# A change to a kernel

A Trainium2 kernel in raw Bass. Each change is traced through the code before it is run; then its result is given, and at the end why.

## The inputs

The reference program's inputs, by name, type and shape:

~~~text
x: float32 [3125, 32]
src: int32 [100000]
dst: int32 [100000]
edge_attr_4: float32 [100000, 4]
L0_gnn_W1: float32 [64, 64]
L0_gnn_b1: float32 [64]
L0_gnn_W2: float32 [64, 128]
L0_gnn_b2: float32 [128]
L0_gnn_W3: float32 [128, 64]
L0_gnn_b3: float32 [64]
L0_gnn_W4: float32 [64, 32]
L0_gnn_b4: float32 [32]
L2_gnn_weight: float32 [32, 32]
L2_gnn_bias: float32 [32]
L3_gnn_Wl1: float32 [32, 256]
L3_gnn_Wr1: float32 [32, 256]
L3_gnn_att1: float32 [8, 32]
L3_gnn_b1: float32 [32]
L3_gnn_g1: float32 [32]
L3_gnn_be1: float32 [32]
L3_gnn_Wl2: float32 [32, 256]
L3_gnn_Wr2: float32 [32, 256]
L3_gnn_att2: float32 [8, 32]
L3_gnn_b2: float32 [32]
L3_gnn_g2: float32 [32]
L3_gnn_be2: float32 [32]
L3_gnn_Wl3: float32 [32, 256]
L3_gnn_Wr3: float32 [32, 256]
L3_gnn_att3: float32 [8, 32]
L3_gnn_b3: float32 [32]
L3_gnn_g3: float32 [32]
L3_gnn_be3: float32 [32]
~~~

## The kernel

This version passes the check below. Parts that the changes do not touch are left out, as marked.

~~~python
from contextlib import ExitStack
import numpy as np
import concourse.bass as bass
from concourse import mybir
ALU = mybir.AluOpType
ACT = mybir.ActivationFunctionType
AX = mybir.AxisListType
F32 = mybir.dt.float32
# ... lines 9 to 14 stand in the diff
E = 100000
W = -(-N // P)
LAST = N - (W - 1) * P
BLOCK = 256
BLOCKS = -(-E // BLOCK)
STEPS = -(-(BLOCKS + W - 1) // 8) * 8
SLOTS = 2 * STEPS
G = SLOTS // 8
HALF = G // 2
ROWS = 4
NO_NODE = 8191
HID = 64
H = 8
HC = H * C
LAYERS = 3
PIECES = 16
PIECE = 4
CHUNK = PIECES * PIECE
CHUNKS = SLOTS // CHUNK
Q = SLOTS // PIECES
LAG = 10
TAIL = G - 8
# ... lines 37 to 49 left out
HK = C + 1
PC = H * HK
NT = -(-(W * P) // 512)
YT = -(-2 * W // 4)
QUADS = -(-W // 4)
TURNS = [x for i in range(2) for x in [("row", 2 * i, 0), ("window", i, 0), ("row", 2 * i, 1), ("row", 2 * i, 2), ("window", i, 1),
                                       ("row", 2 * i + 1, 0), ("row", 2 * i + 1, 1), ("window", i, 2), ("row", 2 * i + 1, 2)]]
SMALL_COPIES = [[(P, 0, 512), (P, 512, 512), (P, 1024, 512), (HID, 1536, P)], [(P, 0, 512), (P, 512, 2 * P), (C, 768, P)]]
assert G % 4 == 0 and SLOTS % CHUNK == 0 and Q % 4 == 0 and G == 8 * CHUNKS
def build(nc, x, edge_blocks, L0, W_gcn, b_gcn, gat, out):
    with ExitStack() as ctx:
        def sb(name, shape, dt=F32):
            return ctx.enter_context(nc.sbuf_tensor(name, shape, dt))
        def sem(name):
            return ctx.enter_context(nc.semaphore(name))
        ps = ctx.enter_context(nc.psum_tensor("ps", [P, 8, 512], F32))
        table = nc.dram_tensor("table", [W * P, TAB], F32).ap()
        turned_dram = nc.dram_tensor("turned_dram", [G, P, 8 * P], BF16).ap()
# ... lines 68 to 73 stand in the diff
        T2 = sb("T2", [P, W, C])
        nodecol = sb("nodecol", [P, 12, W])
        acc = sb("acc", [P, W, 272])
# ... lines 77 to 83 stand in the diff
        packed2 = sb("packed2", [1, G], I32)
# ... lines 85 to 91 stand in the diff
        lanes = sb("lanes", [P, FOLD])
        below = sb("below", [P, 4])
        xT = sb("xT", [P, 2, 512])
        ident = sb("ident", [P, P])
        identb = sb("identb", [P, P], BF16)
        iota = sb("iota", [P, P])
        ones = sb("ones", [P, P])
        w1 = sb("w1", [P, P])
        w2 = sb("w2", [P, 2, P])
        w3 = sb("w3", [P, HID])
        w4 = sb("w4", [P, C])
        bcol = sb("bcol", [P, 2])
        b3row = sb("b3row", [P, HID])
        b4row = sb("b4row", [P, C])
        wg = sb("wg", [P, C])
        bgrow = sb("bgrow", [P, C])
        wcat = [sb(f"wcat{l}", [P, 2, ZC]) for l in range(LAYERS)]
        wsum = [sb(f"wsum{l}", [P, ZC]) for l in range(LAYERS)]
# ... lines 110 to 143 left out
        hotf = hot[:, :, :, :].rearrange("p b j n -> p (b j n)")
# ... lines 145 to 159 left out
        o0, o1, o2 = region0[:, :], region1[:, :], region2[:, :]
        spreads = [t.rearrange("p (q r h) -> p q r h", q=Q, r=PIECES) for t in (o0, accf[:, 0:SLOTS * H])]
        blocks_i = o1[:, 0:4 * 1024].bitcast(I32).rearrange("p (g r) -> p g r", g=4)
        blocks_f = o2[:, 0:4 * 1024].rearrange("p (g r) -> p g r", g=4)
        dstf = o1[:, 0:SLOTS]
        prevf = o1[:, SLOTS:2 * SLOTS]
        signs = accf[:, 4800:4800 + 1024]
        src = o1[:, 4 * 1024 + 2 * SLOTS:4 * 1024 + 3 * SLOTS]
        nodeslots = o1[:, 4 * 1024:4 * 1024 + 2 * SLOTS].rearrange("p (k s) -> p k s", k=2)
# ... lines 169 to 171 left out
        srchot = o1[:, 0:8 * (P + W)].bitcast(BF16).rearrange("p (r j c) -> p r j c", r=2, j=8)
        gone = o2[:, 4 * 1024:4 * 1024 + SLOTS]
        last = o2[:, 4 * 1024 + SLOTS:4 * 1024 + 2 * SLOTS]
        sltmp = xT[:, :, :].rearrange("p a b -> p (a b)")[:, 0:SLOTS]
# ... lines 176 to 185 left out
        one0 = o1[:, 2064:2064 + 4 * C].rearrange("p (b c) -> p b c", b=4)
        dline = [o1[:, 2560 + 512 * k:2560 + 512 * (k + 1)].bitcast(F16) for k in range(2)]
# ... lines 188 to 191 left out
        rows4 = [rows[:, 0, :, :], rows[:, 1, :, :]] + [o0[:, 5120 + 640 * k:5120 + 640 * (k + 1)].rearrange(
            "p (j c) -> p j c", j=8) for k in range(2)]
        parts4 = [r.rearrange("p j c -> p (j c)").bitcast(BF16).rearrange("p (j c) -> p j c", j=8) for r in rows4]
        dhot = [o2[:, 1024 * k:1024 * (k + 1)].rearrange("p (j n) -> p j n", j=8) for k in range(2)]
        picked = [o2[:, 2048 + 1792 * k:2048 + 1792 * (k + 1)].rearrange("p (j g c) -> p j g c", j=8, g=GROUPS)
                  for k in range(2)]
        found32 = o2[:, 5632:5632 + 512].rearrange("p (b j c) -> p b j c", b=2, j=8)
        IOTA, DEG, GB, DB = 5, 7, 2, (4, 6)
        h1 = o1[:, 0:512]
        h2 = o1[:, 512:1536]
        h3 = o1[:, 1536:1536 + 8 * (HID + 1)].rearrange("p (j c) -> p j c", j=8)
        prodself = o0[:, 0:4 * HC].rearrange("p (w c) -> p w c", w=4)
        tabC = o0[:, 1024:1024 + W * 48].bitcast(BF16).rearrange("p (w c) -> p w c", w=W)
        cand = o0[:, 2224:2224 + GROUPS * C].rearrange("p (g c) -> p g c", g=GROUPS)
        bt1 = [o0[:, 2560 + 1024 * k:2560 + 1024 * (k + 1)].bitcast(BF16).rearrange("p (k n e) -> p k n e", k=FOLD, n=4)
               for k in range(2)]
        rline1 = [T2[:, :, :].rearrange("p w c -> p (w c)")[:, 64 + 256 * k:320 + 256 * k].bitcast(F16) for k in range(2)]
# ... lines 209 to 214 stand in the diff
        rz = [r.rearrange("p (k c) -> p k c", k=4) for r in (o2[:, 0:2048], o0[:, 4608:6656])]
        xs = o2[:, 2048:2048 + 2 * CHUNK * HK].rearrange("p (a n j c) -> p a n j c", a=2, n=8, j=8)
        endmax = o0[:, 512:1024]
        ysum = o2[:, 0:W * HC].rearrange("p (w k) -> p w k", w=W)
        yself = o1[:, 0:W * HC].rearrange("p (w k) -> p w k", w=W)
        yT = o0
        YC = accf[:, 0:QUADS * P]
        YJ = accf[:, QUADS * P:2 * QUADS * P]
        XT, Z, LG, PB, AG, MISC = 0, 1, 3, 4, 5, 7
        def sum_bank(k, side, i):
            return Z + i if k >= TAIL and side == 1 else AG + i
        x_in, x_zeroed, zeros_made = sem("x_in"), sem("x_zeroed"), sem("zeros_made")
        exp_asked, exp_done = sem("exp_asked"), sem("exp_done")
        weights_in, weights_zeroed = sem("weights_in"), sem("weights_zeroed")
        edges_in = sem("edges_in")
        wins_read = sem("wins_read")
        dst_floated, signs_summed = sem("dst_floated"), sem("signs_summed")
        wins_spread, wins_summed = sem("wins_spread"), sem("wins_summed")
        lasts_found, lasts_spread = sem("lasts_found"), sem("lasts_spread")
        consts_made = sem("consts_made")
        weights_made = sem("weights_made")
        counts_made = sem("counts_made")
        counts_summed = sem("counts_summed")
        steps_made = sem("steps_made")
        blocks_in = sem("blocks_in")
        blocks_floated = sem("blocks_floated")
        slots_turned = sem("slots_turned")
        slots_copied = sem("slots_copied")
        flags_spread = sem("flags_spread")
        flags_turned = sem("flags_turned")
        flags_copied = sem("flags_copied")
        table_ready = sem("table_ready")
# ... lines 247 to 253 stand in the diff
        r0_in = [sem(f"r0_in{b}") for b in range(2)]
        bt0_made, one0_read, one0_picked, one0_kept = sem("bt0_made"), sem("one0_read"), sem("one0_picked"), sem("one0_kept")
        x0_made, tab0_kept = sem("x0_made"), sem("tab0_kept")
        hot_stored = [sem(f"hot_stored{b}") for b in range(2)]
# ... lines 258 to 264 stand in the diff
        heads_made, tails_turned = sem("heads_made"), sem("tails_turned")
        carry_made, cols_turned = sem("carry_made"), sem("cols_turned")
        d_made, lasts_made, e_made = sem("d_made"), sem("lasts_made"), sem("e_made")
        weight_made, fall_made, fdiag_made = sem("weight_made"), sem("fall_made"), sem("fdiag_made")
        weight_turned, lasts_turned, endmax_copied = sem("weight_turned"), sem("lasts_turned"), sem("endmax_copied")
        fall_spread = sem("fall_spread")
# ... lines 271 to 277 stand in the diff
        h2_summed, h2_made = sem("h2_summed"), sem("h2_made")
        h3_summed, h3_made = sem("h3_summed"), sem("h3_made")
        agg_summed = sem("agg_summed")
        acc_added = sem("acc_added")
        src_abs, src_hot, grp_hot = sem("src_abs"), sem("src_hot"), sem("grp_hot")
        degree_step, degree_summed = sem("degree_step"), sem("degree_summed")
        r_made, r_stored = sem("r_made"), sem("r_stored")
        r1_in = [sem(f"r1_in{b}") for b in range(2)]
        bt1_made, one_read, one_picked, one_kept = sem("bt1_made"), sem("one_read"), sem("one_picked"), sem("one_kept")
        tab_kept = sem("tab_kept")
        r_in = [sem(f"r_in{b}") for b in range(2)]
        dhot_in = [sem(f"dhot_in{b}") for b in range(2)]
        rows_in4 = [sem(f"rows_in{q}") for q in range(4)]
        bt_made, dense_read, picked_made = sem("bt_made"), sem("dense_read"), sem("picked_made")
        found_made = sem("found_made")
        dense_summed, dense_added = sem("dense_summed"), sem("dense_added")
# ... lines 294 to 299 stand in the diff
        zn_summed, zn_read = sem("zn_summed"), sem("zn_read")
        y_asked, y_folded, y_turned, y_copied, y_summed = sem("y_asked"), sem("y_folded"), sem("y_turned"), sem("y_copied"), sem("y_summed")
        bn_asked, bn_summed = sem("bn_asked"), sem("bn_summed")
        xq_turned, xq_made, squared = sem("xq_turned"), sem("xq_made"), sem("squared")
        scaled, norm_turned, x_given, tab_copied = sem("scaled"), sem("norm_turned"), sem("x_given"), sem("tab_copied")
        h3_biased, linked = sem("h3_biased"), sem("linked")
        out_stored = sem("out_stored")
        block = ctx.enter_context(nc.Block())
        n_gat = {3 + l: l for l in range(LAYERS)}
        def piece_of(g):
            return 4 * (g % 2) + g % 8 // 2
        def piece_slots(g):
            c, n = g // 8, piece_of(g)
            return [CHUNK * c + PIECE * n + j for j in range(4)] + [CHUNK * c + CHUNK // 2 + PIECE * n + j for j in range(4)]
        def rows_there(l, g):
            n = l * G + g
            return rows_in3[n % 2], 16 * sum(8 - k % 2 for k in range(n % 2, n + 1, 2))
# ... lines 317 to 325 left out
        def pool_attention(pool, l):
            pool.wait_ge(table_stored, 16 * (l + 4))
            for g in range(G):
# ... lines 329 to 332 left out
                for j, s in enumerate(piece_slots(g)[0:8 - g % 2]):
                    pool.indirect_dma_start(
                        rows[:, n % 2, j, :], None, table,
                        bass.IndirectOffsetOnAxis(ap=idx[:, s:s + 1], axis=0)).then_inc(rows_in3[n % 2], 16)
# ... lines 337 to 384 left out
        def sp_pass0(sp):
# ... lines 386 to 410 left out
            def stores_for(g):
# ... lines 412 to 415 left out
                sp.dma_start(hot_dram[g, :, :], hot[:, b, :, :].rearrange("p j n -> p (j n)")).then_inc(hot_stored[b], 16)
# ... lines 417 to 426 left out
                if g % 8 == 5:
                    sources_for(g // 8 + 2)
            for b in range(2):
                sp.wait_ge(turned_stored[b], 16 * HALF)
                sp.wait_ge(hot_stored[b], 16 * HALF)
        def sp_attention(sp, l):
            sp.wait_ge(table_stored, 16 * (l + 4))
            def rows_for(g):
                b, c, n = g % 2, g // 8, piece_of(g)
                if l * G + g >= 2:
                    sp.wait_ge(x_made, 4 * (l * G + g - 1))
                load_windows(sp, packed2, slice(g, g + 1), b)
                for half in range(2):
                    at = 512 * (n % 2)
                    sp.dma_start(turned[:, b, 512 * half:512 * (half + 1)],
                                 turned_dram[8 * c + 4 * half + n // 2, :, at:at + 512]).then_inc(halves_in[b], 16)
            def hot_for(k):
# ... lines 444 to 452 stand in the diff
                    return
                at = l * CHUNKS + c
                if at >= 2:
                    sp.wait_ge(bt1_made, FOLD * (at - 1))
                first = CHUNK * c + CHUNK // 2 + 4 * PIECE + PIECE - 1
                sp.dma_start(rline1[at % 2].rearrange("p (n e) -> p n e", n=4),
                             r_dram.rearrange("a (f e) -> (a f) e", f=2)[first:first + 13:4, :].partition_broadcast(P)
                             ).then_inc(r1_in[at % 2], 16)
            numbers_for(0)
            rows_for(0)
            rows_for(1)
            numbers_for(1)
            for u in range(G + LAG):
                if u % 8 == 5:
                    numbers_for(u // 8 + 2)
                if u + 2 < G:
                    rows_for(u + 2)
# ... lines 470 to 558 left out
        def act_pass0(act):
            for s in range(G + 1):
                if s > 0:
                    act.wait_ge(h1_summed, s)
                    act.activation(h1, ps[:, 4, :], ACT.Relu, bias=bcol[:, 0:1]).then_inc(h1_made, 1)
                    act.wait_ge(h2_summed, s)
                    act.activation(h2, ps[:, 5:7, :].rearrange("p k c -> p (k c)"), ACT.Relu, bias=bcol[:, 1:2]
                                   ).then_inc(h2_made, 1)
                if s < G:
                    act.wait_ge(x0_made, 4 * (s + 1))
                    act.activation(xT[:, s % 2, :], ps[:, 0, :], ACT.Copy).then_inc(xT_copied, 1)
        def act_attention(act, l):
            def keep(g):
                act.wait_ge(*rows_there(l, g))
                n = 8 - g % 2
                act.activation(xs[:, (g // 8) % 2, g % 8, 0:n, 0:C], rows[:, (l * G + g) % 2, 0:n, 0:C], ACT.Copy).then_inc(xs_kept, 1)
            def turn(g):
                act.wait_ge(x_made, 4 * (l * G + g + 1))
                act.activation(xT[:, g % 2, :], ps[:, XT, :], ACT.Copy).then_inc(xt_ready, 1)
            def leaky(g, t):
                act.wait_ge(z_summed, 4 * (l * G + g) + 2 * t + 2)
                if g >= 2:
# ... lines 581 to 594 stand in the diff
                phase, done = u % 8, u // 8 - 1
                if phase == 0 and 0 <= done < CHUNKS:
                    act.wait_ge(l_summed, 4 * (l * G + 8 * done + 8))
                    act.activation(lg, ps[:, LG, :], ACT.Copy).then_inc(lg_copied, 1)
                if phase == 2 and 0 <= done < CHUNKS:
                    act.wait_ge(lasts_turned, l * CHUNKS + done + 1)
# ... lines 601 to 613 stand in the diff
                    act.wait_ge(e_made, l * CHUNKS + done + 1)
                    act.activation(fall[:, :], fall[:, :], ACT.Exp).then_inc(fall_made, 1)
# ... lines 616 to 621 stand in the diff
                if g >= 2:
                    act.wait_ge(degree_step, g - 1)
                for j in range(8):
                    last_ = act.activation(srchot[:, b, j, 0:P], iota[:, :], ACT.Abs, bias=src_b[:, 8 * g + j:8 * g + j + 1])
                last_.then_inc(src_abs, 1)
                act.wait_ge(src_abs, g + 1)
                act.activation(srchot[:, b, :, 0:P], srchot[:, b, :, 0:P], ACT.Relu, bias=ones[:, 0:1], scale=-1.0
                               ).then_inc(src_hot, 1)
        def act_small(act, n):
            act.wait_ge(small_turned, n + 1)
            for rows_, k, c in SMALL_COPIES[n]:
                act.activation(nodeT[0:rows_, k:k + c], ps[0:rows_, k // 512, k % 512:k % 512 + c], ACT.Copy
                               ).then_inc(small_copied, 1)
        def act_table(act, n):
            act.wait_ge(x_given, n)
            act.activation(tab[:, :, 0:C], (T1[:, :, :] if n < 3 else X[:, :, :]), ACT.Copy).then_inc(tab_copied, 1)
        def act_root(act, n):
# ... lines 639 to 641 left out
        def _(act):
# ... lines 643 to 652 left out
            for g in range(4):
                ns = min(P, STEPS - P * g)
                act.wait_ge(slots_turned, 4 + g + 1)
                for r, to in enumerate((prevf, nextf)):
                    for hf in range(2):
                        k = 2 * r + hf
                        act.activation(to.rearrange("p (s f) -> p s f", f=2)[:, P * g:P * g + ns, hf],
                                       ps[:, 2 * g + 1, k * P:k * P + ns], ACT.Copy).then_inc(slots_copied, 1)
            act.wait_ge(lasts_found, 1)
            for q in range(PIECE):
                act.activation(spreads[1].rearrange("p (c q) r h -> p c q r h", c=CHUNKS)[:, :, q, :, :],
                               last.rearrange("p (c r q) -> p c q r", c=CHUNKS, r=PIECES)[:, :, q, :].unsqueeze(3).broadcast_to(
                                   [P, CHUNKS, PIECES, H]), ACT.Copy, scale=-BIG).then_inc(lasts_spread, 1)
            for n in range(2 * Q // 4):
# ... lines 667 to 669 left out
                act.activation(tile[:, 4 * k:4 * k + 4, :].rearrange("p g e -> p (g e)"), ps[:, n % 8, :], ACT.Copy
# ... lines 671 to 684 left out
            for to, of in ((XQ[:, 0:512], ps[:, 2, :]), (XQ[:, 512:768], ps[:, 3, 0:256]), (XQ[0:C, 768:896], ps[0:C, 3, 256:384])):
                act.activation(to, of, ACT.Copy).then_inc(xq_made, 1)
            for l in range(LAYERS):
# ... lines 688 to 692 left out
                for n in range(YT):
                    c = min(4, 2 * W - 4 * n) * P
                    act.wait_ge(y_turned, l * YT + n + 1)
                    act.activation(yT[:, 512 * n:512 * n + c], ps[:, 1 + n % 6, 0:c], ACT.Copy).then_inc(y_copied, 1)
# ... lines 697 to 706 left out
        def pe_pass0(pe):
# ... lines 708 to 718 left out
            def rows_in(g):
# ... lines 720 to 725 left out
                for kind, j, s in TURNS:
                    for side in range(2):
# ... lines 728 to 732 left out
                        elif 4 * side + j < 7:
# ... lines 734 to 736 left out
                        elif s == 0:
# ... lines 738 to 756 left out
            def sums(g):
# ... lines 758 to 760 left out
                for j in range(8):
                    k = j // 2
                    mm = pe.matmul(ps[:, 2, k * (HID + 1):(k + 1) * (HID + 1)], hot[:, g % 2, j, :], h3[:, j, :],
# ... lines 764 to 849 left out
        def pe_attention(pe, l):
            def rows_in(g):
# ... lines 852 to 858 left out
                for kind, j, s in TURNS:
                    for side in range(2):
# ... lines 861 to 867 left out
                        elif at < 7 or g % 2 == 0:
# ... lines 869 to 873 left out
                        elif s == 0:
# ... lines 875 to 905 left out
                pe.wait_ge(bt1_made, FOLD * (at + 1))
                if l * G + g > 1:
                    pe.wait_ge(one_picked, (l * G + g) // 2)
                for k in range(FOLD):
                    cols = len(range(k, W, FOLD)) * C
                    for s in range(3):
                        mm = pe.matmul(ps[:, AG, 272:272 + cols], bt1[at % 2][:, k, m, :],
                                       tabC[:, k::FOLD, s * C:(s + 1) * C], start=(k == 0 and s == 0),
                                       stop=(k == FOLD - 1 and s == 2), skip_group_check=True)
                mm.then_inc(one_read, 1)
            def self_sums(i):
                if i > 0:
                    pe.wait_ge(zn_read, l * W + 4 * i)
                for q in range(min(4, W - 4 * i)):
                    pe.matmul(ps[:, 4 + q, 0:ZC], XQ[q * C:(q + 1) * C, i * P:(i + 1) * P], wsum[l][q * C:(q + 1) * C, :],
                              start=True, stop=True).then_inc(zn_summed, 1)
            def sums_half(k, side):
# ... lines 923 to 929 stand in the diff
                    if of_bank > 0 and not (k == TAIL and side == 1):
                        pe.wait_ge(att_added, of_bank)
# ... lines 932 to 939 stand in the diff
            pe.wait_ge(tab_kept, l + 1)
            rows_in(0)
            read_one(1)
            for u in range(G + LAG):
                phase, done, k = u % 8, u // 8 - 1, u - LAG
                at = l * CHUNKS + done
                ends = 0 <= done < CHUNKS
                if u < G:
                    z_half(u, 0)
                if phase == 1 and ends:
                    pe.wait_ge(carry_made, at + 1)
                    for m in range(2):
                        pe.transpose(ps[:, MISC, m:m + 1], staterow[0:1, m, :], ident[0:1, 0:1]).then_inc(cols_turned, 1)
                if u < QUADS:
                    pe.wait_ge(one_picked, (l * G + u + 3) // 2)
                    self_sums(u)
                if u >= 8 and u % 2 == 0 and u + 3 < G:
# ... lines 957 to 963 left out
                if phase == 2 and ends and done > 0:
# ... lines 965 to 973 left out
                if phase == 0 and ends:
                    pe.wait_ge(heads_made, at + 1)
                    for m, col in enumerate((upto[:, 511:512], anyF[:, done:done + 1], most_[:, 0:1],
                                             anyR[:, done:done + 1])):
# ... lines 978 to 980 left out
                if phase == 1 and ends:
                    pe.wait_ge(weight_made, at + 1)
                    if at > 0:
                        pe.wait_ge(px_made, 2 * (l * G + 8 * done))
# ... lines 985 to 992 left out
                if phase == 1 and ends:
# ... lines 994 to 1021 left out
        def pe_attention_out(pe, l):
# ... lines 1023 to 1031 left out
            for n in range(YT):
# ... lines 1033 to 1039 left out
                for k in range(4 * n, min(4 * n + 4, 2 * W)):
                    w, t = k // 2, k % 2
                    to = ps[:, 1 + n % 6, (k % 4) * P:(k % 4 + 1) * P]
                    if folded:
                        mm = pe.transpose(to, ysum[:, w, t * P:(t + 1) * P], ident[:, :])
                    else:
                        for part in (ysum, yself):
                            mm = pe.matmul(to, part[:, w, t * P:(t + 1) * P], ident[:, :], start=(part is ysum),
                                           stop=(part is yself))
# ... lines 1049 to 1112 left out
        def _(v):
# ... lines 1114 to 1138 left out
            def layernorm(of):
# ... lines 1140 to 1142 left out
                tt(T2[:, :, :], of, wide(mean, C), ALU.subtract)
# ... lines 1144 to 1148 left out
            def give_table(of, first=False):
# ... lines 1150 to 1155 left out
                tt(T2[:, :, :], of, hi, ALU.subtract)
                cp(mid, T2[:, :, :])
                tt(lo, T2[:, :, :], mid, ALU.subtract)
# ... lines 1159 to 1179 left out
            ends, starts, shift, incr = (win[:, k, :] for k in range(6, 10))
# ... lines 1181 to 1190 left out
            tt(steps[:, 0:W], blk1[:, 1:W + 1], blk0[:, 0:W], ALU.subtract)
# ... lines 1192 to 1194 left out
            link(v.tensor_tensor_scan(ends[:, 0:W], ones[:, 0:W], steps[:, 0:W], 0.0, ALU.mult, ALU.add))
            link(v.memset(starts[:, 0:1], 0.0))
            cp(starts[:, 1:W + 1], ends[:, 0:W])
            tt(shift, blk0, starts, ALU.subtract)
            tt(incr[:, 0:W], shift[:, 1:W + 1], shift[:, 0:W], ALU.subtract)
            tt(cmp4, wide(step4, W), down(ends[:, 0:W], 4), ALU.is_ge)
# ... lines 1201 to 1236 left out
            for r, to in enumerate((src, dstf)):
                for g in range(4):
                    ns = min(P, STEPS - P * g)
                    v.wait_ge(slots_turned, g + 1)
                    for hf in range(2):
                        k = r * 2 + hf
                        cp(to.rearrange("p (s f) -> p s f", f=2)[:, P * g:P * g + ns, hf], ps[:, 2 * g, k * P:k * P + ns])
# ... lines 1244 to 1251 left out
            to = spreads[0].rearrange("p (c q) r h -> p c q r h", c=CHUNKS)
            for q in range(PIECE):
                ts(to[:, :, q, :, :], of[:, :, q, :].unsqueeze(3).broadcast_to([P, CHUNKS, PIECES, H]), -BIG, None, ALU.mult)
# ... lines 1255 to 1259 left out
            ts(gone, valid, 1.0, BIG, ALU.subtract, ALU.mult)
# ... lines 1261 to 1266 left out
            for q in (1, 3):
                at = w1[q * C:(q + 1) * C, (q // 2) * HID:(q // 2 + 1) * HID]
                tt(at, at, w1less[q * C:(q + 1) * C, :], ALU.subtract)
# ... lines 1270 to 1293 left out
            def hot0(g):
# ... lines 1295 to 1300 left out
                v.tensor_tensor(hot[:, b, :, :], wide(dloc[:, 8 * g:8 * g + 8], P), down(ps[:, 3, 0:P], 8),
# ... lines 1302 to 1339 left out
            def prepare0(n):
# ... lines 1341 to 1347 left out
                if n == 2:
                    stt(src_b, src_a, float(P), src, ALU.mult, ALU.subtract)
# ... lines 1350 to 1367 left out
                if 26 <= n < 26 + 4 * LAYERS:
                    l, part = (n - 26) // 4, (n - 26) % 4
                    if part == 0:
                        stt(tmp2, wcat[l][:, :, 0:HC], 0.2, down(attrow[l][:, :], 2), ALU.mult, ALU.mult)
                    if part == 1:
# ... lines 1373 to 1376 left out
                    if part == 2:
                        for k in range(2):
                            tt(wsum[l][:, 0:HC], wsum[l][:, 0:HC], wcat[l][:, k, 0:HC], ALU.add)
                    if part == 3:
# ... lines 1381 to 1383 left out
                if 40 <= n < 40 + CHUNKS:
                    c = n - 40
                    for f, to in ((newF, anyF), (newR, anyR)):
                        link(v.tensor_reduce(to[:, c:c + 1], f[:, 4 * c:4 * c + 4, :].rearrange("p q e -> p (q e)"),
# ... lines 1388 to 1558 left out
            def pick_one(l, g):
                at = (l * G + g) // 2
                v.wait_ge(one_read, at + 1)
                if at > 0:
                    v.wait_ge(one_kept, at)
                v.tensor_tensor(cand, ps[:, AG, 272:272 + GROUPS * C].rearrange("p (g c) -> p g c", g=GROUPS),
                                wide(spanhot[:, g // 2, :], C), ALU.mult).then_inc(one_picked, 1)
                v.wait_ge(one_picked, at + 1)
                v.tensor_reduce(xs[:, (g // 8) % 2, g % 8, 7, 0:C], cand.rearrange("p g c -> p c g"), AX.X, ALU.add
                                ).then_inc(one_kept, 1)
            def attention(l):
                def found(k):
                    code = v.value_load(packed2[0:1, k:k + 1], min_val=0, max_val=(1 << 20) - 1)
                    return [window_of(v, code, i) for i in range(4)]
                def weigh(k, side):
                    n = piece_of(k)
                    if k % 8 == 0:
                        v.wait_ge(weight_turned, l * CHUNKS + k // 8 + 1)
# ... lines 1577 to 1587 stand in the diff
                        v.wait_ge(xs_kept, l * G + k + 1)
                        if k % 2 == 1:
                            v.wait_ge(one_kept, (l * G + k) // 2 + 1)
                    to = px[k % 2][:, j:j + 2, 0:PC].rearrange("p j (h k) -> p j h k", k=HK)
                    at = ps[:, PB, :].rearrange("p (j a r) -> p a j r", j=4, a=2)[:, side, 2 * i:2 * i + 2, H * n:H * n + H]
                    made = v.tensor_tensor(to, at.unsqueeze(3).broadcast_to([P, 2, H, HK]),
                                           xs[:, (k // 8) % 2, k % 8, j:j + 2, :].unsqueeze(2).broadcast_to([P, 2, H, HK]),
                                           ALU.mult)
                    if i == 1:
                        made.then_inc(px_made, 1)
                def add_one(k, side, i, windows):
                    m = 4 * (l * G + k) + 2 * side + i
                    at = acc[:, bass.ds(windows[2 * side + i], 1), 0:PC + H].rearrange("p a c -> p (a c)")
                    v.wait_ge(att_summed, m + 1)
                    v.wait_ge(att_added, m)
                    v.tensor_tensor(at, at, ps[:, sum_bank(k, side, i), 0:PC + H], ALU.add).then_inc(att_added, 1)
                def add(k, side, windows):
                    for i in range(2):
# ... lines 1606 to 1629 left out
                    else:
                        link(v.memset(ahead[:, 0, :, 0:1], -BIG))
                    v.sem_inc(carry_made, 1)
                def settle(c):
                    at = l * CHUNKS + c
                    v.wait_ge(cols_turned, 2 * at + 2)
                    cp(carrycol[:, :], ps[:, MISC, 0:2])
                    link(scan_ahead(c, carrycol[:, 0:1]))
                    link(scan_back(c, carrycol[:, 1:2]))
                    v.tensor_tensor(weight, lg, most_, ALU.subtract).then_inc(d_made, 1)
                    v.wait_ge(lasts_turned, at)
                    v.scalar_tensor_tensor(lasts, newR[:, 4 * c:4 * c + 4, :].rearrange("p q e -> p (q e)"), -1.0, most_,
                                           ALU.is_lt, ALU.mult).then_inc(lasts_made, 1)
                    tt(fall[:, :], carrycol[0:H, 0:1], most_[0:H, 0:1], ALU.subtract)
                    v.tensor_scalar(fall[:, :], fall[:, :], 0.0, first_old[0:H, c:c + 1], ALU.min, ALU.mult).then_inc(e_made, 1)
                for u in range(8, G + LAG):
                    phase, c, k = u % 8, u // 8 - 1, u - LAG
# ... lines 1647 to 1652 stand in the diff
                    windows = found(k) if 0 <= k < G else None
                    if phase == 2 and ends and c > 0:
                        at = acc[:, bass.ds(windows[0], 1), 0:PC].rearrange("p a (h k) -> p (a h) k", k=HK)
                        v.wait_ge(att_added, 4 * (l * G + k))
                        link(v.tensor_tensor(at, at, fscale[:, :].unsqueeze(2).broadcast_to([P, H, HK]), ALU.mult))
                    def pick():
                        if u % 2 == 0 and u + 3 < G:
                            pick_one(l, u + 3)
                    if phase in (3, 4) and u // 8 + 1 < CHUNKS:
                        for q in range(2):
                            stationary_one(l, u // 8 + 1, 2 * (phase - 3) + q)
                    if phase == 0 and ends:
                        if k + 1 >= 0 and k + 1 < G:
                            weigh(k + 1, 0)
                        v.wait_ge(lg_copied, l * CHUNKS + c + 1)
                        link(scan_ahead(c, -BIG))
# ... lines 1669 to 1680 stand in the diff
                        pick()
                        v.wait_ge(fall_made, l * CHUNKS + c + 1)
                        v.scalar_tensor_tensor(fdiag[:, :], ident[0:H, 0:H], fall[:, 0:1], ident[0:H, 0:H],
                                               ALU.mult, ALU.subtract).then_inc(fdiag_made, 1)
                        if windows:
                            add(k, 1, windows)
                        weigh(k + 1, 0)
                        weigh(k + 1, 1)
                    elif k >= TAIL:
                        for side in range(2):
                            for i in range(2):
                                if k + 1 < G:
                                    weigh_two(k + 1, side, i)
                                add_one(k, side, i, windows)
                    else:
                        if 0 <= k + 1 < G:
# ... lines 1697 to 1707 stand in the diff
                give_table(X[:, :, :])
                v.tensor_copy(tabC, tabparts[:, :, 2 * C:5 * C]).then_inc(tab_kept, 1)
                for k in range(FOLD):
                    stationary_one(l, 0, k)
                pick_one(l, 1)
                for i in range(8):
                    if i in (3, 4):
                        for k in range(2):
                            stationary_one(l, 1, 2 * (i - 3) + k)
                    n = min(4, W - 4 * i)
                    for q in range(n):
                        v.wait_ge(zn_summed, l * W + 4 * i + q + 1)
                        stt(prodself[:, q, :], ps[:, 4 + q, 0:HC], 0.0, attrow[l][:, :], ALU.max, ALU.mult)
                        link(v.tensor_copy(lself[:, 4 * i + q, :], ps[:, 4 + q, HC:ZC]))
                        v.sem_inc(zn_read, 1)
                    if n > 0:
                        link(v.tensor_reduce(selfsum[:, 0:n, :].rearrange("p w h -> p (w h)"),
# ... lines 1725 to 1729 left out
                link(v.memset(xs[:, :, :, :, C:HK], 1.0))
# ... lines 1731 to 1733 left out
                tt(a, acc[:, :, PC:PC + H], wide(empty[:, :], H), ALU.add)
                tt(m, a, lself[:, :, :], ALU.max)
                tt(s0, a, m, ALU.subtract)
                tt(s1, lself[:, :, :], m, ALU.subtract)
                v.sem_inc(exp_asked, 1)
                v.wait_ge(exp_done, l + 1)
                sums4 = acc[:, :, 0:PC].rearrange("p w (h k) -> p w h k", k=HK)
# ... lines 1741 to 1760 left out
                for k, (p_, a, b) in enumerate(sizes):
                    to = YC[0:p_, a:b]
# ... lines 1763 to 1765 left out
                    if l < LAYERS - 1:
                        ts(to, of, chan[l][0:p_, 0:1], None, ALU.add)
                        stt(to, to, 0.01, to, ALU.mult, ALU.max)
                        tt(to, to, XQ[0:p_, a:b], ALU.add)
                    else:
                        stt(to, of, chan[l][0:p_, 0:1], XQ[0:p_, a:b], ALU.add, ALU.add)
# ... lines 1772 to 1824 left out
~~~

## The check

Each version is built for the chip and then run in the instruction-level simulator with its race detector on. The run must end, and the outputs must be finite and agree with the reference within bounds. A version can fail by a data race, a semaphore race, a deadlock, NaN or inf, wrong values, a read of memory that it has not written, or a refusal by the build. The simulator fills memory that was never written with NaN and refuses most reads of bytes that still belong to an earlier tile.

## Change 1, to the kernel above

~~~diff
--- before.py
+++ after.py
@@ -9,6 +9,7 @@
 BF16 = mybir.dt.bfloat16
 I32 = mybir.dt.int32
 F16 = mybir.dt.float16
+F32R = mybir.dt.float32r
 P = 128
 N = 3125
 C = 32
@@ -68,6 +69,13 @@
         d_dram = nc.dram_tensor("d_dram", [STEPS, BLOCK], F16).ap()
         r_dram = nc.dram_tensor("r_dram", [STEPS, BLOCK], F16).ap()
         hot_dram = nc.dram_tensor("hot_dram", [G, P, 8 * P], F32).ap()
+        hot = sb("hot", [P, 2, 8, P])
+        hot_at = nc.sbuf_base - 4 * 2 * 8 * P
+        region1 = sb("region1", [P, SLOTS * H])
+        region1_at = nc.sbuf_base - 4 * SLOTS * H
+        hotr = nc.alloc_sbuf_tensor_at("hotr", [P, 2, 8, P], F32R, offset=hot_at)
+        pxh = nc.alloc_sbuf_tensor_at("pxh", [P, 2, 4, 272], F32R, offset=region1_at)
+        pxl = nc.alloc_sbuf_tensor_at("pxl", [P, 2, 4, 272], F32R, offset=region1_at + 4 * 8 * 272)
         X = sb("X", [P, W, C])
         XQ = sb("XQ", [P, QUADS * P])
         T1 = XQ[:, 0:W * C].rearrange("p (w c) -> p w c", c=C)
@@ -77,7 +85,6 @@
         idx = sb("idx", [P, SLOTS], I32)
         dloc = sb("dloc", [P, SLOTS])
         region0 = sb("region0", [P, SLOTS * H])
-        region1 = sb("region1", [P, SLOTS * H])
         region2 = sb("region2", [P, SLOTS * H])
         newF = sb("newF", [P, Q, P], BF16)
         newR = sb("newR", [P, Q, P], BF16)
@@ -85,7 +92,6 @@
         packed = sb("packed", [1, G], I32)
         rows = sb("rows", [P, 3, 8, TAB])
         x0_dram = nc.dram_tensor("x0_dram", [P, W * C], F32).ap()
-        hot = sb("hot", [P, 2, 8, P])
         turned = sb("turned", [P, 2, 8 * P], BF16)
         xwin = sb("xwin", [P, 2, 4, 3 * C], BF16)
         gmask = sb("gmask", [P, 2, 8, GROUPS])
@@ -209,6 +215,8 @@
         hotb = o1[:, 2560:3584].bitcast(BF16).rearrange("p (b j n) -> p b j n", b=2, j=8)
         rowparts = [rows[:, b, :, :].rearrange("p j c -> p (j c)").bitcast(BF16).rearrange("p (j c) -> p j c", j=8)
                     for b in range(3)]
+        pxh32 = pxh[:, :, :, :].bitcast(F32)
+        pxf = o1[:, 8 * 272:16 * 272].rearrange("p (a j c) -> p a j c", a=2, j=4)
         px = [o1[:, k * 8 * 272:(k + 1) * 8 * 272].rearrange("p (j c) -> p j c", j=8) for k in range(2)]
         lg, upto, most_, weight = (o1[:, 4352 + 512 * k:4352 + 512 * (k + 1)] for k in range(4))
         lasts = o0[:, 0:512]
@@ -247,7 +255,7 @@
         table_stored = sem("table_stored")
         idx_made = sem("idx_made")
         gathered = [sem(f"gathered{b}") for b in range(3)]
-        rows_in3 = [sem(f"rows_in3_{b}") for b in range(3)]
+        rows_in3 = [sem(f"rows_in3_{b}") for b in range(2)]
         x0_stored, x0_in = sem("x0_stored"), sem("x0_in")
         hot_made = sem("hot_made")
         d_in = [sem(f"d_in{b}") for b in range(2)]
@@ -258,7 +266,6 @@
         hot_in = [sem(f"hot_in{q}") for q in range(2)]
         firsts_made, firsts_spread = sem("firsts_made"), sem("firsts_spread")
         acc_zeroed = sem("acc_zeroed")
-        att_spread = sem("att_spread")
         halves_in = [sem(f"halves_in{b}") for b in range(2)]
         x_made, xt_ready, xs_kept = sem("x_made"), sem("xt_ready"), sem("xs_kept")
         rz_made, l_summed, lg_copied = sem("rz_made"), sem("l_summed"), sem("lg_copied")
@@ -271,7 +278,6 @@
         pm_made, att_summed, att_added = sem("pm_made"), sem("att_summed"), sem("att_added")
         turned_made = sem("turned_made")
         turned_stored = [sem(f"turned_stored{b}") for b in range(2)]
-        turned_in = [sem(f"turned_in{b}") for b in range(2)]
         xwin_in = [sem(f"xwin_in{b}") for b in range(2)]
         xT_copied = sem("xT_copied")
         h1_summed, h1_made = sem("h1_summed"), sem("h1_made")
@@ -294,6 +300,7 @@
         plain_hot, plain_summed, plain_added = sem("plain_hot"), sem("plain_summed"), sem("plain_added")
         z_summed = sem("z_summed")
         px_made = sem("px_made")
+        wx_made, ph_made, fl_made = sem("wx_made"), sem("ph_made"), sem("fl_made")
         root_asked, root_done = sem("root_asked"), sem("root_done")
         small_asked, small_turned, small_copied = sem("small_asked"), sem("small_turned"), sem("small_copied")
         small_summed = sem("small_summed")
@@ -444,9 +451,10 @@
                 b, c, n = k % 2, k // 8, piece_of(k)
                 if k >= 2:
                     sp.wait_ge(att_summed, 4 * (l * G + k - 1))
+                to = hotr[:, b, :, :].bitcast(F32) if k < TAIL else hot[:, b, :, :]
                 for half in range(2):
                     at = 512 * (n % 2)
-                    sp.dma_start(hot[:, b, 4 * half:4 * half + 4, :].rearrange("p j n -> p (j n)"),
+                    sp.dma_start(to[:, 4 * half:4 * half + 4, :].rearrange("p j n -> p (j n)"),
                                  hot_dram[8 * c + 4 * half + n // 2, :, at:at + 512]).then_inc(hot_in[b], 16)
             def numbers_for(c):
                 if c >= CHUNKS:
@@ -581,14 +589,23 @@
                     act.wait_ge(l_summed, 4 * (l * G + 2 * (g // 2)))
                 for side in range(2):
                     act.activation(rz[g % 2][:, 2 * t + side, :], ps[:, Z + side, :], ACT.Relu).then_inc(rz_made, 1)
+            def ends_of(k):
+                n = piece_of(k)
+                return endmax.rearrange("p (j a r) -> p a j r", j=4, a=2)[:, :, :, H * n:H * n + H]
             def weights_of(k):
-                n = piece_of(k)
-                if k >= 2:
-                    act.wait_ge(att_summed, 4 * (l * G + k - 1))
-                to = px[k % 2].rearrange("p (a j) c -> p a j c", a=2)
-                act.activation(to[:, :, :, PC:PC + H],
-                               endmax.rearrange("p (j a r) -> p a j r", j=4, a=2)[:, :, :, H * n:H * n + H],
-                               ACT.Copy).then_inc(pm_made, 1)
+                if l * G + k > 0:
+                    act.wait_ge(att_summed, 4 * (l * G + (k - 1 if k > TAIL else k)))
+                to = px[k % 2].rearrange("p (a j) c -> p a j c", a=2) if k >= TAIL else pxh[:, :, :, :]
+                act.activation(to[:, :, :, PC:PC + H], ends_of(k), ACT.Copy).then_inc(pm_made, 2)
+            def ends_half(k, side):
+                act.wait_ge(att_summed, 4 * (l * G + k - 1) + 2 * side + 2)
+                act.activation(pxf[:, side, :, PC:PC + H], ends_of(k)[:, side, :, :], ACT.Copy).then_inc(pm_made, 1)
+            def high_half(k, side):
+                n = PC if k % 8 == 0 else PC + H
+                act.wait_ge(wx_made, 2 * (l * TAIL + k) + side + 1)
+                if k % 8 != 0:
+                    act.wait_ge(pm_made, 2 * (l * G + k) + side + 1)
+                act.activation(pxh[:, side, :, 0:n], pxf[:, side, :, 0:n], ACT.Copy).then_inc(ph_made, 1)
             keep(0)
             turn(0)
             for u in range(G + LAG):
@@ -601,13 +618,22 @@
                     act.activation(endmax, ps[:, MISC, :], ACT.Copy).then_inc(endmax_copied, 1)
                     act.wait_ge(endmax_copied, l * CHUNKS + done + 1)
                     weights_of(8 * done)
+                    if 8 * done < TAIL:
+                        high_half(8 * done, 0)
                 if u < G:
                     leaky(u, 0)
+                if phase == 2 and 0 <= done < CHUNKS and 8 * done < TAIL:
+                    high_half(8 * done, 1)
                 k = u + 1 - LAG
-                if 0 <= k < G and k % 8 != 0:
+                split = 0 <= k < TAIL and k % 8 != 0
+                if split:
+                    ends_half(k, 0)
+                elif TAIL < k < G:
                     weights_of(k)
                 if u < G:
                     leaky(u, 1)
+                if split:
+                    high_half(k, 0)
                 if phase == 1 and 0 <= done < CHUNKS:
                     act.wait_ge(d_made, l * CHUNKS + done + 1)
                     act.activation(weight, weight, ACT.Exp).then_inc(weight_made, 1)
@@ -616,6 +642,9 @@
                 if u + 1 < G:
                     keep(u + 1)
                     turn(u + 1)
+                if split:
+                    ends_half(k, 1)
+                    high_half(k, 1)
         def act_degree(act):
             for g in range(G):
                 b = g % 2
@@ -923,7 +952,10 @@
                 b = k % 2
                 if side == 0:
                     pe.wait_ge(hot_in[b], 32 * (l * HALF + k // 2 + 1))
-                    pe.wait_ge(pm_made, l * G + k + 1)
+                    if k < TAIL and k % 8 == 0:
+                        pe.wait_ge(fl_made, l * (CHUNKS - 1) + k // 8 + 1)
+                    elif k >= TAIL:
+                        pe.wait_ge(pm_made, 2 * (l * G + k) + 2)
                 pe.wait_ge(px_made, 2 * (l * G + k) + side + 1)
                 for i in range(2):
                     of_bank = 4 * (l * G + k) + 2 * side + i - (3 if k > TAIL else 1)
@@ -932,8 +964,14 @@
                     if side == 1 and i == 0:
                         pe.wait_ge(one_picked, (l * G + min(k + LAG + 4, G)) // 2)
                     for j in range(2):
-                        mm = pe.matmul(ps[:, sum_bank(k, side, i), 0:PC + H], hot[:, b, 4 * side + 2 * i + j, :],
-                                       px[b][:, 4 * side + 2 * i + j, :], start=(j == 0), stop=(j == 1))
+                        if k >= TAIL:
+                            mm = pe.matmul(ps[:, sum_bank(k, side, i), 0:PC + H], hot[:, b, 4 * side + 2 * i + j, :],
+                                           px[b][:, 4 * side + 2 * i + j, :], start=(j == 0), stop=(j == 1))
+                        else:
+                            for part in (pxh, pxl):
+                                mm = pe.matmul(ps[:, sum_bank(k, side, i), 0:PC + H], hotr[:, b, 4 * side + 2 * i + j, :],
+                                               part[:, side, 2 * i + j, :], start=(j == 0 and part is pxh),
+                                               stop=(j == 1 and part is pxl))
                     mm.then_inc(att_summed, 1)
             pe.wait_ge(table_ready, 4 + l)
             pe.wait_ge(xq_made, 3 + 2 * l)
@@ -1577,11 +1615,25 @@
                     v.wait_ge(xs_kept, l * G + k + 1)
                     if k % 2 == 1:
                         v.wait_ge(one_kept, (l * G + k) // 2 + 1)
-                    to = px[k % 2][:, 4 * side:4 * side + 4, 0:PC].rearrange("p j (h k) -> p j h k", k=HK)
+                    if k < TAIL and l * G + k > 0:
+                        v.wait_ge(att_summed, 4 * (l * G + k - 1) + 2 * side + 2)
+                    to = pxf[:, side, :, 0:PC] if k < TAIL else px[k % 2][:, 4 * side:4 * side + 4, 0:PC]
+                    to = to.rearrange("p j (h k) -> p j h k", k=HK)
                     at = ps[:, PB, :].rearrange("p (j a r) -> p a j r", j=4, a=2)[:, side, :, H * n:H * n + H]
                     v.tensor_tensor(to, at.unsqueeze(3).broadcast_to([P, 4, H, HK]),
                                     xs[:, (k // 8) % 2, k % 8, 4 * side:4 * side + 4, :].unsqueeze(2).broadcast_to([P, 4, H, HK]),
-                                    ALU.mult).then_inc(px_made, 1)
+                                    ALU.mult).then_inc(wx_made if k < TAIL else px_made, 1)
+                def low_half(k, side):
+                    n = PC if k % 8 == 0 else PC + H
+                    v.wait_ge(ph_made, 2 * (l * TAIL + k) + side + 1)
+                    v.tensor_tensor(pxl[:, side, :, 0:n], pxf[:, side, :, 0:n], pxh32[:, side, :, 0:n], ALU.subtract
+                                    ).then_inc(px_made, 1)
+                def low_ends(k):
+                    n = piece_of(k)
+                    v.wait_ge(pm_made, 2 * (l * G + k) + 2)
+                    v.tensor_tensor(pxl[:, :, :, PC:PC + H],
+                                    endmax.rearrange("p (j a r) -> p a j r", j=4, a=2)[:, :, :, H * n:H * n + H],
+                                    pxh32[:, :, :, PC:PC + H], ALU.subtract).then_inc(fl_made, 1)
                 def weigh_two(k, side, i):
                     n, j = piece_of(k), 4 * side + 2 * i
                     if i == 0:
@@ -1647,6 +1699,10 @@
                     ends = 0 <= c < CHUNKS
                     if phase == 1 and ends:
                         settle(c)
+                    if phase == 2 and ends and k < TAIL:
+                        low_half(k, 0)
+                        low_ends(k)
+                        low_half(k, 1)
                     if phase == 2 and ends and c > 0:
                         v.wait_ge(fall_spread, l * (CHUNKS - 1) + c)
                         ts(fscale[:, :], ps[:, MISC, 0:H], first_hot[:, c:c + 1], 1.0, ALU.mult, ALU.add)
@@ -1669,12 +1725,16 @@
                         scan_back(c, -BIG).then_inc(heads_made, 1)
                         if windows:
                             add(k, 0, windows)
+                        if 0 <= k + 1 < G:
+                            low_half(k + 1, 0)
                         pick()
                         if 0 <= k + 1 < G:
                             weigh(k + 1, 1)
                         exchange(c)
                         if windows:
                             add(k, 1, windows)
+                        if 0 <= k + 1 < G:
+                            low_half(k + 1, 1)
                     elif phase == 1 and ends:
                         if windows:
                             add(k, 0, windows)
@@ -1697,11 +1757,15 @@
                             weigh(k + 1, 0)
                         if windows:
                             add(k, 0, windows)
+                        if 0 <= k + 1 < G:
+                            low_half(k + 1, 0)
                         pick()
                         if 0 <= k + 1 < G:
                             weigh(k + 1, 1)
                         if windows:
                             add(k, 1, windows)
+                        if 0 <= k + 1 < G:
+                            low_half(k + 1, 1)
             sizes = ((P, 0, 512), (P, 512, 768), (C, 768, 768 + LAST))
             selfsum = T2f[:, 0:4 * H].rearrange("p (w h) -> p w h", w=4)
             for l in range(LAYERS):
~~~

### Trace

1. Hunks in order.
 - Adds `F32R`. Moves `hot` and `region1` forward and places `hotr`, `pxh`, `pxl` over them by byte offset.
 - Adds views `pxh32` and `pxf`. `rows_in3` goes from 3 to 2 semaphores; `att_spread` and `turned_in` go; `wx_made`, `ph_made`, `fl_made` come.
 - SP loads the one-hots through `hotr` for k < TAIL.
 - ACT gets `ends_of`, `ends_half`, `high_half` and a new `weights_of`, with new places in its loop.
 - PE waits on `fl_made` or `pm_made` and runs float32r pairs into the same banks.
 - Vector `weigh` writes `pxf`; `low_half` and `low_ends` are added in phases 0, 1, 2 and the general branch.

2. Sizes. STEPS = 416, SLOTS = 832, G = 104, CHUNKS = 13, TAIL = 96, PC = 264. `hot` is 4\*2\*8\*128 = 8192 bytes and `region1` is 26624; both are multiples of 32, so subtracting the size from `sbuf_base` gives the start if the base grows by the tensor size. The allocator's lines are not visible. `pxh` covers floats 0 to 2175 of `region1`, `pxl` 2176 to 4351. `lg` starts at 4352, so nothing is overrun. SBUF does not grow.

3. `pxf` is `o1[:, 2176:4352]`, the same bytes as `pxl`. Is the low part computed over its own input? `low_half` reads `pxf[:, side, :, 0:n]` and writes the identical elements of `pxl`, so it is an elementwise in-place subtract at equal addresses, not a shifted overlap.

4. Semaphores. Printed users of `rows_in3` index by `n % 2`. `pm_made` gets 2 per k: `weights_of` adds 2, two `ends_half` add 1 each. `wx_made` and `ph_made` get 2\*96 per layer and thresholds use `l * TAIL + k`. `fl_made` gets 12 per layer, matching `CHUNKS - 1`. `px_made` remains 2 per k. The Trainium skill's overview lists compute increments as 1, while `then_inc(pm_made, 2)` adds 2; no printed builder check settles this, so it is a small build risk.

5. First trip, k = 0. Vector at u = 9 runs `weigh(0, 0)` and `weigh(0, 1)`, giving wx = 2. ACT at u = 10 copies endmax and runs `weights_of(0)` (pm = 2), then `high_half(0, 0)` (ph = 1), `leaky(10, 0)`, `high_half(0, 1)` (ph = 2). Vector at u = 10 runs `low_half(0, 0)`, `low_ends(0)` (fl = 1), `low_half(0, 1)`. PE waits for fl ≥ 1 and px ≥ 1, then px ≥ 2. PE prints `z_half(u, 0)` near the top of its step, so `leaky(10, 0)` can be met before those sums.

6. Does Vector read its own fresh write without an order? The VectorE page says DRAIN does not protect a same-engine read-after-write. `low_half` waits `ph_made`; ACT raises that only after waiting `wx_made` from `weigh`. The chain covers `pxf`. On ACT, `high_half` reads end columns written by `ends_half` and waits `pm_made` first. At k % 8 == 0 it touches only 264 columns, and the 8 end columns come from `weights_of` and `low_ends`.

7. Write-after-read for k = 1, side 0. `weigh(1, 0)` and `ends_half(1, 0)` both wait att_summed ≥ 2, which are both sums of side 0 of k = 0. Those sums waited for `low_half(0, 0)` and `low_ends(0)`, so no reader of `pxh` or `pxl` side 0 remains. Side 1 waits for 4. The single buffer is guarded per half. `endmax` read by `low_ends` is finished before sums of the same k, which ACT has waited on before the next endmax copy.

8. Middle trip, u = 21, k = 11. Vector: `weigh(12, 0)`, `add(11, 0)`, `low_half(12, 0)`, no pick since u is odd, `weigh(12, 1)`, `add(11, 1)`, `low_half(12, 1)`. ACT: `leaky(21, 0)`, `ends_half(12, 0)` at att_summed ≥ 46, `leaky(21, 1)`, `high_half(12, 0)`, `keep`/`turn(22)`, `ends_half(12, 1)` at ≥ 48, `high_half(12, 1)`. PE sums (11, 1) wait att_added 45 and 46, both from `add(11, 0)`, which precedes any new wait.

9. Even u: can the pick close a cycle? PE's side 1 sum waits `one_picked`; pick now follows `low_half(k + 1, 0)`, which follows ACT `high_half`, which follows `leaky(u, 1)`, which needs `z_half(u, 1)`. A cycle exists only if PE issues `sums_half(k, 1)` before `z_half(u, 1)`. Those PE lines are left out. The printed ACT order fits z0, sums0, z1, sums1, which is free of a cycle, but it does not prove it.

10. Phase 0, u = 16, k + 1 = 7: `low_half(7, 0)` precedes pick and `exchange`. ACT takes `lg_copied` first in its step, so Vector's `lg_copied` wait does not depend on it. Phase 1 of PE waits px ≥ 2\*8\*done, now the count of `low_half(8*done - 1, 1)`, issued by Vector in the preceding step and fed by ACT there. That is later than before but not circular, and still implies PB was read.

11. Last split and switch. k = 95 is reached as k + 1 at u = 104, phase 0. At u = 105 Vector does `add(95, 1)` before `weigh(96, ...)` writes px[0], which is `pxh`; all sums of 95 are over. `weights_of(96)` waits 384, and `weights_of(97)` also waits 384 before touching px[1]. Phase 2 at k = 96 skips the low parts because k < TAIL fails. In the next layer `weights_of(0)` waits 4\*l\*G and `low_half(0, ...)` counts from l\*TAIL, consistent with the totals of step 4.

12. Operands. `hotr` is loaded through a float32 bitcast, so the SP DMA does not cast; the Trainium skill's DMA page allows casts only from GpSimd and says a float32r destination always casts. `pxh` and `pxl` are written as float32r by ACT and Vector, legal SBUF writers. PE reads `hotr` as float32r with both operands of one dtype. The one-hots are exact, and high plus residual restores the product closely. `start` is set only on j = 0 with `pxh`, `stop` only on j = 1 with `pxl`; 272 columns fit one bank.

13. Weighing. Counts, aliasing and tail handover close. Open points are PE's hidden half order, acceptance of the aliased float32r tensors by the build, and the increment of 2. The riskiest new access is the in-place `pxl` write, closed by `v.wait_ge(ph_made, 2 * (l * TAIL + k) + side + 1)`. The forecast is a pass.

Verdict before the run: it passes the check (chance of passing: 70 in 100).

### Result

The version passed the check. It also gave the right result on a Trainium2 chip.

## Why change 1 passed

A near version read memory that it had not written, or went out of bounds:

~~~text
RuntimeError: Attempt to read data for sbuf tensor region1 (id: 7) accessed memory that's potentially conflicting with
  - pxh_50 (line 77, 
~~~

From that version to this one:

~~~diff
--- before.py
+++ after.py
@@ -216,5 +216,6 @@
         rowparts = [rows[:, b, :, :].rearrange("p j c -> p (j c)").bitcast(BF16).rearrange("p (j c) -> p j c", j=8)
                     for b in range(3)]
-        pxh32, pxf = (o1[:, k * 8 * 272:(k + 1) * 8 * 272].rearrange("p (a j c) -> p a j c", a=2, j=4) for k in range(2))
+        pxh32 = pxh[:, :, :, :].bitcast(F32)
+        pxf = o1[:, 8 * 272:16 * 272].rearrange("p (a j c) -> p a j c", a=2, j=4)
         px = [o1[:, k * 8 * 272:(k + 1) * 8 * 272].rearrange("p (j c) -> p j c", j=8) for k in range(2)]
         lg, upto, most_, weight = (o1[:, 4352 + 512 * k:4352 + 512 * (k + 1)] for k in range(4))
~~~

The easiest break is the name under which overlaid bytes are read. `pxh` is placed at `region1_at`, so `pxh` and `region1` share floats 0 to 2175. ACT writes the high part as `pxh[:, side, :, 0:n]`. Vector then reads those bytes in `low_half`, and in `low_ends` the end columns that `weights_of` wrote as `pxh`.

The near version built `pxh32` from `o1`, a view of `region1`. Its run stopped on a read of `region1` that conflicts with `pxh_50`. The message gives no instruction pair; the subtracts that read `pxh32` are the likely readers. The line `pxh32 = pxh[:, :, :, :].bitcast(F32)` keeps reader and writer on one tensor. The rule, from the message and the stated check, is that most reads of bytes last written under one tensor are refused when made under another.

The other overlays obey it too. `pxf` is written and read through `o1`. `pxl` is written by Vector and read by PE as `pxl`. For k < TAIL, `hotr` is both the DMA target and the PE operand. At k % 8 == 0, `low_half` stops at `PC`, so it does not read `pxf` end columns that `low_ends` wrote as `pxl`. From TAIL on, `px` is written and read through `region1`.

Data order is separate: waits on `wx_made`, `ph_made`, `pm_made`, `fl_made`, `px_made` and the per-half `att_summed`, among others, carry it.

The trace in hindsight. The forecast was right. Two statements are false, and neither changes the verdict. Step 1 lists phase 1 among the places that gain `low_half` or `low_ends`; the diff adds calls only in phases 0 and 2 and in the general branch. Step 8 says that `add(11, 0)` precedes any new wait; `weigh(12, 0)` comes before it and now waits att_summed ≥ 46. That wait closes no cycle, because the sums of (11, 0) need `att_added` 43 and 44, which `add(10, 1)` raised in the step before, `px_made` 23, which `low_half(11, 0)` raised in that step too, and the `hot_in` load, whose own wait is for earlier sums and which stands in SP's queue behind waits that earlier steps meet. Otherwise steps 4 to 8 and 11 close the order and the reuse, and their counts recompute: 12 `fl_made` per layer, 46 and 48 for k = 12, 384 for both k = 96 and k = 97.

The naming risk was not reached. Step 3 compares bytes only, step 12 looks at the `hotr` bitcast only for a cast, and step 13 ranks the in-place `pxl` write first. The source of `pxh32` was not examined. Step 9 rested on left-out PE lines.

The simulator pass settles that the build takes the aliased float32r tensors and `then_inc(pm_made, 2)`, and that the hidden PE order does not deadlock there. The separate chip result shows a right answer on trn2.

To carry over. When a second tensor is placed over another tensor's bytes, check for each read that it goes through the tensor that last wrote those bytes, including bitcast views and partial column ranges, as well as checking the waits.
